# A change to a kernel

A Trainium2 kernel in raw Bass. Each change is traced through the code before it is run; then its result is given, and at the end why.

## The kernel

This version passes the check below. Parts that the changes do not touch are left out, as marked.

~~~python
from contextlib import ExitStack
import concourse.bass as bass
from concourse import mybir
ALU = mybir.AluOpType
ACT = mybir.ActivationFunctionType
AX = mybir.AxisListType
F32 = mybir.dt.float32
BF16 = mybir.dt.bfloat16
I32 = mybir.dt.int32
P = 128
EPS = 1e-5
BIG = float(2.0 ** 100)
SLOPE = 0.2
NO_NODE = 20000
UNROLL = 32
# ... lines 16 to 21 stand in the diff
FINE = 256
LIN = 7
XW = 132
AW = 133
def gnn(nc, A, out):
    N, DF = A["x"].shape
    E = A["src"].shape[0]
    DE = A["edge_attr_64"].shape[1]
    H, C = A["att_src"].shape
    HID = A["L2_W1"].shape[1]
    G = -(-N // P)
    T = -(-E // P)
    FULL = N // P
    TAIL = N - FULL * P
    STEPS = -(-(T + G - 1) // UNROLL) * UNROLL
    BODIES = STEPS // UNROLL
    CH = STEPS // P
    HI = G
    AC = SUB * HI
# ... lines 41 to 45 left out
    LAST = E - P
# ... lines 47 to 49 left out
    assert AC <= 512 and ASTEPS >= T + SG + 1 and (G - 1) % 3 == 0 and T <= 2048
    def dram(name, shape, dt):
        return nc.dram_tensor(name, shape, dt).ap()
    dst_pad = dram("dst_pad", [TP, P], I32)
    src_pad = dram("src_pad", [TP, P], I32)
    src_steps = dram("src_steps", [P, STEPS], I32)
# ... lines 56 to 61 stand in the diff
    tab_y1 = dram("tab_y1", [G * P, HID], F32)
    tab_y2 = dram("tab_y2", [G * P, HID], F32)
    tab_ps = dram("tab_ps", [G * P, P], F32)
    with ExitStack() as ctx:
        def sb(name, shape, dt=F32):
            return ctx.enter_context(nc.sbuf_tensor(name, shape, dt))
        def sem(name):
            return ctx.enter_context(nc.semaphore(name))
        X = sb("X", [P, G, P])
        ACC = sb("ACC", [P, G, AW])
        region = sb("region", [P, G * (XW + 2 * P)])
        TA = region[:, 0:G * XW].rearrange("p (g c) -> p g c", g=G)
        TB = region[:, G * XW:G * (XW + P)].rearrange("p (g c) -> p g c", g=G)
        TC = region[:, G * (XW + P):].rearrange("p (g c) -> p g c", g=G)
        region16 = region[:].bitcast(BF16)
        parts = region16[:, 0:G * 3 * P]
        acols = region16[:, G * 3 * P:G * 3 * P + 3 * P // SUB * AC].rearrange("p (b c) -> p b c", b=3)
        node_ad = sb("node_ad", [P, G, 2 * H])
        node_as = sb("node_as", [P, G, H])
        node_max = sb("node_max", [P, G, H])
        stat = sb("stat", [P, 4, G])
        count = sb("count", [P, G])
# ... lines 84 to 103 stand in the diff
        cmp = setup[:, 2 * VCH * P:3 * VCH * P]
        dg = setup[:, 3 * VCH * P:4 * VCH * P].rearrange("p (c v) -> p c v", c=VCH)
        first_i = setup[0:1, 4 * VCH * P:4 * VCH * P + T].bitcast(I32)
        first = setup[0:1, 0:T]
        vcol = sb("vcol", [P, 2, VCH])
        sidx = sb("sidx", [P, 5, CH])
# ... lines 110 to 117 stand in the diff
        for room in (ACC[:].rearrange("p g a -> p (g a)").bitcast(BF16), region16):
            LO.append(room[:, 0:4 * P].rearrange("p (k c) -> p k c", k=4))
# ... lines 120 to 138 stand in the diff
        p_self = tc[:, 2 * ACH * P + G * H:2 * ACH * P + 2 * G * H].rearrange("p (g h) -> p g h", g=G)
        flat = got[:].rearrange("p r w -> p (r w)")
        stage = flat[:, 0:LIN * P].rearrange("p (j c) -> p j c", j=LIN)
        xT = flat[:, LIN * P:2 * LIN * P].rearrange("p (j c) -> p j c", j=LIN)
        PS = ctx.enter_context(nc.psum_tensor("PS", [P, 8, 512], F32))
        ps_flat = PS[:].rearrange("p b c -> p (b c)")
        lin_in = ps_flat[:, 0:LIN * P].rearrange("p (j c) -> p j c", j=LIN)
        lin_o = ps_flat[:, 1024:1024 + LIN * 2 * P].rearrange("p (j c) -> p j c", j=LIN)
        s_in = sem("inputs_landed")
# ... lines 148 to 160 left out
        s_steps = sem("step_tables_written")
# ... lines 162 to 164 left out
        s_slot = sem("gather_slot_free")
# ... lines 166 to 174 left out
        s_tabw = sem("table_written")
# ... lines 176 to 189 left out
        class Pass:
            def __init__(self, name):
                self.idx = [sem(f"{name}_indices_landed{i}") for i in range(UNROLL // QUARTER)]
                self.got = [sem(f"{name}_gathered{i}") for i in range(RING)]
                self.d = sem(f"{name}_onehot_ready")
                self.seg = sem(f"{name}_segment_sums_ready")
                self.done = sem(f"{name}_step_done")
        main, fall = Pass("edge"), Pass("fallback")
        s_d, s_seg, s_done = main.d, main.seg, main.done
# ... lines 199 to 202 left out
        s_dT = sem("onehot_transposed")
        s_dTc = sem("onehotT_stored")
        s_ex = sem("expanded")
# ... lines 206 to 219 stand in the diff
        ag16 = sb("ag16", [P, ACH], mybir.dt.int16)
        BATCHES = STEPS // BATCH
        IN_BODY = UNROLL // BATCH
        def free(ap, w):
            return ap.unsqueeze(2).to_broadcast([P, ap.shape[1], w])
        def across(ap, n):
            return ap.unsqueeze(1).to_broadcast([P, n, ap.shape[1]])
        def part_table(w):
            return parts[:, 0:G * 3 * w].rearrange("p (g k c) -> p g k c", g=G, k=3)
        def at_start(i, k, n):
# ... lines 230 to 235 stand in the diff
            for j in range(3):
                group(0, j)
            with eng.Fori(1, (G - 1) // 3) as i:
                for j in range(3):
                    group(i, j)
            group((G - 1) // 3, 0)
        def choose(eng, d, dense, general):
            reg = eng.alloc_register(f"most_edges{d}")
            eng.load([reg], flag_i[0:1, 0:1])
            most = eng.snap(reg, min_val=0, max_val=1 << 24)
# ... lines 246 to 251 left out
        def _(sp):
# ... lines 253 to 257 left out
            for pad, lst, f in ((dst_pad, A["dst"], 0), (src_pad, A["src"], 1)):
                pf = pad.rearrange("t p -> (t p)")
                body = (T - 1) * P
                sp.dma_start(pf[0:body].rearrange("(a b) -> a b", b=P), lst[0:body].rearrange("(a b) -> a b", b=P)).then_inc(s_pad, 16)
                sp.dma_start(pad[T - 1:TP, :], fill[0:TP - T + 1, f, :]).then_inc(s_pad1, 16)
# ... lines 263 to 267 left out
            for n, w in enumerate(("gatT", "skipT", "WlT", "WrT")):
                sp.dma_start(wts[:, n, :], A[w]).then_inc(s_in, 16)
            sp.dma_start(wts[:, 4, 0:HID], A["L2_W1"]).then_inc(s_in, 16)
            sp.dma_start(wts[0:HID, 5, :], A["L2_W2"]).then_inc(s_in, 16)
            sp.dma_start(wts[:, 6, :], A["L3_W1"][0:P]).then_inc(s_in, 16)
            sp.dma_start(wts[:, 7, :], A["L3_W1"][P:2 * P]).then_inc(s_in, 16)
            sp.dma_start(wts[:, 8, :], A["L3_W2"]).then_inc(s_in, 16)
            sp.dma_start(wts[:, 9, :], A["L3_Wg"][0:P]).then_inc(s_in, 16)
# ... lines 276 to 282 stand in the diff
                sp.dma_start(rows[:, n, 0:row.shape[0]], row.partition_broadcast(P)).then_inc(s_in, 16)
            sp.wait_ge(s_tix, 3)
            with nc.allow_non_contiguous_dma(reason="small tables"):
                sp.dma_start(group_steps.rearrange("a (c p) -> p (a c)", p=P), tile_i[:, 0, :]).then_inc(s_steps, 16)
                sp.dma_start(base_steps.rearrange("a (c p) -> p (a c)", p=P), tile_i[:, 2, :]).then_inc(s_steps, 16)
                sp.wait_ge(s_atix, 2)
                sp.dma_start(asteps.rearrange("a (c p) -> p (a c)", p=P), ag16[:, :]).then_inc(s_steps, 16)
# ... lines 290 to 297 stand in the diff
                sp.wait_ge(s_tabr, n)
                sp.dma_start(tab.rearrange("(g p) f -> p g f", p=P), view).then_inc(s_tabw, 16)
            def first_indices(S, p):
                if p:
                    sp.wait_ge(S.done, p * STEPS)
                for r in range(UNROLL // QUARTER):
                    sp.dma_start(idx[:, r * QUARTER:(r + 1) * QUARTER], src_steps[:, r * QUARTER:(r + 1) * QUARTER]).then_inc(S.idx[r], 16)
            def refresh(S, p, i, r):
                sp.wait_ge(S.done, i * UNROLL + (r + 1) * QUARTER)
                at = (i - p * BODIES + 1) * UNROLL + r * QUARTER
                sp.dma_start(idx[:, r * QUARTER:(r + 1) * QUARTER], src_steps[:, bass.ds(at, QUARTER)]).then_inc(S.idx[r], 16)
# ... lines 309 to 326 left out
            def column_body(p, i, peeled, last):
                part = ABODY[p] // (UNROLL // QUARTER)
                at, behind = (part - 1, 1) if p == 0 else (part // 2, 2)
# ... lines 330 to 349 left out
            def dense(d):
                def load(i, j):
                    n = d * G + 3 * i + j
                    if not (isinstance(i, int) and i == 0):
                        sp.wait_ge(s_dmm, n - 2)
                    at = (3 * i + j) * (P // SUB) + 1
                    sp.dma_start(acols[:, j, :].rearrange("p (g c) -> p g c", g=P // SUB), adj[:, bass.ds(at, P // SUB), :]).then_inc(s_aload[j], 16)
                sp.wait_ge(s_parts, d + 1)
                dense_groups(sp, load)
            for d, (tab, view) in enumerate(((tab_x, X[:, :, :]), (tab_y1, Y), (tab_y2, Y))):
                write_table(2 + d, tab, view)
                sp.wait_ge(s_tabw, 16 * (2 + d))
                if d == 0:
# ... lines 363 to 390 stand in the diff
            sp.wait_ge(s_out, 32)
        @block.gpsimd
        def _(pool):
            nc.gpsimd.memset(fill[:, 0, :], NO_NODE).then_inc(s_fill, 1)
            nc.gpsimd.memset(fill[:, 1, :], 0).then_inc(s_fill, 1)
            nc.gpsimd.memset(ident[:], 0.0).then_inc(s_pool, 1)
            exact = dict(allow_small_or_imprecise_dtypes=True)
            nc.gpsimd.iota(iota[:], [[1, P]], base=0, channel_multiplier=0, **exact).then_inc(s_iota, 1)
            nc.gpsimd.iota(iota16[:], [[1, AC]], base=0, channel_multiplier=0, **exact).then_inc(s_iota, 1)
            nc.gpsimd.iota(sidx[:, 0, 0:CH], [[P, CH]], base=0, channel_multiplier=1, **exact).then_inc(s_iota, 1)
            nc.gpsimd.iota(atile[:, 0, :], [[P, ACH]], base=0, channel_multiplier=1, **exact).then_inc(s_iota, 1)
            nc.gpsimd.iota(vcol[:, 0, :], [[SUB * P, VCH]], base=SUB, channel_multiplier=SUB, **exact).then_inc(s_iota, 1)
            nc.gpsimd.iota(srow, [[1, VCH * P]], base=1, channel_multiplier=0, **exact).then_inc(s_iota, 1)
# ... lines 404 to 408 left out
            def tile_gather(cc, index):
                for f, pad in enumerate((dst_pad, src_pad)):
                    if cc >= 2:
                        pool.wait_ge(s_tf, 2 * (cc - 2) + f + 1)
                    nc.gpsimd.indirect_dma_start(
                        out=tile_rows[:, cc % 2, f, :], out_offset=None, in_=pad,
                        in_offset=bass.IndirectOffsetOnAxis(ap=index, axis=0)).then_inc(s_trow[2 * (cc % 2) + f], 16)
# ... lines 416 to 420 left out
            def gathers(S, p, tab, w, written):
                pool.wait_ge(s_tabw, 16 * written)
                def body(i, first):
                    for k in range(UNROLL):
                        r = k // QUARTER
                        if k % QUARTER == 0:
                            pool.wait_ge(S.idx[r], i * 16 + 16)
                        if not (first and p == 0 and k < RING):
                            pool.wait_ge(S.done, i * UNROLL + k - RING + 1)
                        pool.sem_inc(s_slot, 1)
                        nc.gpsimd.indirect_dma_start(
                            out=got[:, k % RING, 0:w], out_offset=None, in_=tab,
                            in_offset=bass.IndirectOffsetOnAxis(ap=idx[:, k:k + 1], axis=0)).then_inc(S.got[k % RING], 16)
                body(p * BODIES, True)
                with pool.Fori(p * BODIES + 1, (p + 1) * BODIES) as i:
                    body(i, False)
            gathers(main, 0, tab_proj, XW, 1)
            gathers(main, 1, tab_proj, XW, 1)
            pool.wait_ge(s_flag, 1)
# ... lines 440 to 446 stand in the diff
            first = p * BODIES
            beside = ABODY[p] if sub else 0
            behind = eng is nc.scalar or (eng is nc.tensor and p == 1)
# ... lines 450 to 455 left out
            def body(i, peeled):
                for k in range(UNROLL):
                    if k % 16 == 0 and loads:
                        loads(i, k // 16)
                    if not behind:
                        adjacency(i, k)
                    for lag, fn in stages:
                        if k >= lag:
                            fn(i, k - lag)
                        elif not peeled:
                            fn(i - 1, k - lag + UNROLL)
                    if behind:
                        adjacency(i, k)
# ... lines 469 to 472 left out
            most = max(lag for lag, _ in stages)
# ... lines 474 to 479 left out
        def group_loader(eng, p, lag, name):
            regs = [eng.alloc_register(f"{name}{k}") for k in range(16)]
            def loads(i, n):
                eng.load(regs, gtab[0:1, bass.ds((i - p * BODIES) * UNROLL + 16 * n + 16 - lag, 16)])
            def group(k):
                return eng.snap(regs[(k + lag) % 16], min_val=0, max_val=G - 1)
            return loads, group, regs
        def small_loader(eng, p, name):
            regs = [eng.alloc_register(f"{name}{k}") for k in range(16)]
            def loads(i, n):
                eng.load(regs, atab[0:1, bass.ds(adjacency_step(p, i, 16 * n) + 16, 16)])
            def group(k):
                return eng.snap(regs[k % 16], min_val=0, max_val=SG)
# ... lines 493 to 498 left out
        LINEARS = (
# ... lines 500 to 511 left out
        def _(pe):
# ... lines 513 to 545 left out
            def segment_sum(S, w, rhs, ready, paired=False):
                base = BODIES if S is main else 0
                def fn(i, k):
                    ready(i, k)
                    if paired:
                        if k % 2 == 0 and not opens(1, i, k, 4):
                            pe.wait_ge(S.done, i * UNROLL + k - 2)
                    elif not opens(base // BODIES, i, k, 2):
                        pe.wait_ge(S.done, i * UNROLL + k - 1)
                    nc.tensor.matmul(sums_bank(k, w, paired), D[:, k % DRING, :], rhs(k), start=True, stop=True).then_inc(S.seg, 1)
                return fn
# ... lines 557 to 583 left out
                def fn(i, kb):
                    b = adjacency_step(p, i, kb)
                    g = small(kb)
                    pe.wait_ge(s_ahot, 2 * b + 2)
                    if not at_start(i, kb, 2):
                        pe.wait_ge(s_acp, b - 1)
                    nc.tensor.matmul(PS[:, bass.ds(((g + 1) & 3) + 2, 1), 0:AC].rearrange("p a c -> p (a c)"), zero16[:], KEY[p][:, kb % 4, :],
                                     start=True, stop=False, skip_group_check=True)
                    nc.tensor.matmul(PS[:, bass.ds((g & 3) + 2, 1), 0:AC].rearrange("p a c -> p (a c)"), LO[p][:, kb % 4, :], KEY[p][:, kb % 4, :],
                                     start=False, stop=False, skip_group_check=True).then_inc(s_amm, 1)
# ... lines 594 to 597 left out
            loads, group, regs = group_loader(pe, 1, 4, "peg")
            def expand_scores(i, k):
                if k % BATCH == 0:
# ... lines 601 to 604 left out
                    for j in range(BATCH):
                        mm = nc.tensor.matmul(PS[:, 1, j * 2 * H:(j + 1) * 2 * H], DT[:, j, :],
# ... lines 607 to 617 left out
            def dense(d, w):
                table = part_table(w)
                pe.wait_ge(s_parts, d + 1)
                def multiply(i, j):
# ... lines 622 to 625 left out
                    for h in range(HI):
                        mm = nc.tensor.matmul(PS[:, j, 0:3 * w], cols[:, :, h], table[:, h, :, :].rearrange("p k c -> p (k c)"),
                                              start=(h == 0), stop=(h == HI - 1))
                    mm.then_inc(s_dmm, 1)
# ... lines 630 to 634 left out
            nc.tensor.transpose(PS[0:1, 0, 0:P], flag[:, 0:1], ident[:]).then_inc(s_flagf, 1)
            pe.wait_ge(s_flag, 1)
            linear_after = {0: (1, 2, 3), 1: (), 2: (4, 5)}
            for d, w in enumerate((P, HID, HID)):
                choose(pe, d, lambda: dense(d, w),
# ... lines 640 to 668 stand in the diff
        def _(act):
            act.sem_inc(s_linX, 1)
            requests = [0]
            def serve(out_, in_, func, scale=1.0):
# ... lines 673 to 675 left out
            def linear(L):
                tab = LINEARS[L][0]
                act.wait_ge(s_linr, L + 1)
                with act.Fori(L * NL, (L + 1) * NL) as i:
                    act.wait_ge(s_linT, i + 1)
                    nc.scalar.copy(stage, tab[:, bass.ds((i - L * NL) * LIN, LIN), 0:P]).then_inc(s_linw, 1)
                    act.wait_ge(s_linT, i + 2)
                    act.wait_ge(s_linY, i + 1)
                    nc.scalar.copy(xT, lin_in).then_inc(s_linX, 1)
# ... lines 685 to 693 left out
            def store_onehotT(i, k):
# ... lines 695 to 707 left out
            def column_copier(p):
                loads, small, regs = small_loader(act, p, f"aca{p}_")
                def fn(i, kb):
                    b = adjacency_step(p, i, kb)
                    g = small(kb)
                    if not at_start(i, kb, 1):
                        act.wait_ge(s_acp, b)
                    act.wait_ge(s_amm, b + 1)
                    if not at_start(i, kb, 6):
                        act.wait_ge(s_adma[(kb - 6) % 8], adjacency_step(p, i, 0) * 2 + 16 * ((kb - 6) // 8 + 1))
                    nc.scalar.copy(astage[:, bass.ds((g + 7) & 7, 1), :].rearrange("p a c -> p (a c)"),
                                   PS[:, bass.ds(((g + 3) & 3) + 2, 1), 0:AC].rearrange("p a c -> p (a c)")).then_inc(s_acp, 1)
# ... lines 720 to 727 left out
            def weights(i, k):
                if k % BATCH == 0:
# ... lines 730 to 734 left out
                    nc.scalar.activation(p4[:, slot], z4[:, slot, 2], ACT.Exp).then_inc(s_p, 1)
# ... lines 736 to 743 left out
            serve(TA[:, :, 0:P], TA[:, :, 0:P], ACT.Tanh)
            norm()
            linear(3)
# ... lines 747 to 763 stand in the diff
            serve(TC, TC, ACT.Tanh)
            norm()
            norm()
        @block.vector
        def _(dve):
            v = nc.vector
            dve.sem_inc(s_linO, 2)
# ... lines 771 to 773 left out
            def link(ins):
                chain[0] += 1
                ins.then_inc(s_chain, 1)
                dve.wait_ge(s_chain, chain[0])
# ... lines 778 to 781 left out
            def linear():
                L = linears[0]
# ... lines 784 to 792 left out
                        ins = v.tensor_tensor(o, o, y, ALU.add) if mode == "add" else v.tensor_copy(o, y)
                        ins.then_inc(s_linO, 2 // len(outs))
                dve.wait_ge(s_linO, 2 * (L + 1) * NL + 2)
            def layernorm(Z, scratch):
# ... lines 797 to 804 left out
                link(v.tensor_tensor(Z, Z, free(stat[:, 3, :], P), ALU.mult))
            def row(n, w=P):
                return across(rows[:, n, 0:w], G)
# ... lines 808 to 813 stand in the diff
                link(v.tensor_scalar(nident[:, h, :], ident[:], -BIG, None, ALU.mult))
            dve.wait_ge(s_dst, 32)
            link(v.tensor_copy(first, first_i))
            dve.sem_inc(s_vrow, 1)
# ... lines 818 to 822 left out
            dve.sem_inc(s_vrow, 1)
# ... lines 824 to 845 left out
            def tile_columns(first_c, chunks, convert, outs):
                lo, hi = 2 * first_c, 2 * (first_c + chunks)
                for n in range(lo, hi + 2):
# ... lines 849 to 854 left out
                    if n >= lo + 2:
                        m = n - 2
                        dve.wait_ge(s_tt, m + 1)
                        at = (m - lo) // 2 * P
                        v.tensor_copy(outs[m % 2][:, at:at + P], PS[:, 2 + m % 2, 0:P]).then_inc(s_tc, 1)
# ... lines 860 to 865 stand in the diff
            def column_or_place(c, b, f):
                if f == 0:
                    return v.tensor_scalar(tile_f[:, b, 0, :], tile_rows[:, b, 0, :], atile[:, 3, c:c + 1], None, ALU.subtract)
                return v.tensor_copy(tile_f[:, b, 1, :], tile_rows[:, b, 1, :])
            tile_columns(CH, ACH, column_or_place, (akey, alo))
# ... lines 871 to 877 left out
            def onehot(S, p):
                def fn(i, k):
                    if k % BATCH == 0:
                        g = i * UNROLL + k
                        if S is main and p == 0:
                            if not at_start(i, k, DRING):
                                dve.wait_ge(s_max, g + BATCH - DRING)
                        elif S is main:
                            if not opens(1, i, k, DRING):
                                dve.wait_ge(S.seg, g - STEPS + BATCH - DRING)
                        elif not at_start(i, k, DRING):
                            dve.wait_ge(S.seg, g + BATCH - DRING)
                        at, slot = (i - p * BODIES) * UNROLL + k, k % DRING
                        v.tensor_tensor(D[:, slot:slot + BATCH, :], across(iota[:], BATCH), free(dloc[:, bass.ds(at, BATCH)], P),
                                        ALU.is_equal).then_inc(S.d, BATCH)
# ... lines 893 to 907 left out
            loads, group, regs = group_loader(dve, 0, 6, "dvg")
# ... lines 909 to 930 left out
                def fn(i, kb):
                    b = adjacency_step(p, i, kb)
                    if kb % 2 == 0 and not at_start(i, kb, 4):
                        dve.wait_ge(s_amm, b - 2)
                    v.tensor_scalar(LO[p][:, kb % 4, :], iota16[:, 0:P], alo[:, bass.ds(b, 1)], None, ALU.is_equal).then_inc(s_ahot, 1)
                    v.tensor_scalar(KEY[p][:, kb % 4, :], iota16[:], akey[:, bass.ds(b, 1)], None, ALU.is_equal).then_inc(s_ahot, 1)
# ... lines 937 to 952 left out
            def add_sums(S, w, group, paired=False):
                def fn(i, k):
                    g = i * UNROLL + k
                    if not paired:
                        dve.wait_ge(S.seg, g + 1 - (STEPS if S is main else 0))
                    elif k % 2 == 0:
                        dve.wait_ge(S.seg, g + 2 - STEPS)
                    if not at_start(i, k, 1):
                        dve.wait_ge(S.done, g)
                    a = ACC[:, bass.ds(group(k), 1), 0:w].rearrange("p a c -> p (a c)")
                    v.tensor_tensor(a, a, sums_bank(k, w, paired), ALU.add).then_inc(S.done, 1)
                return fn
# ... lines 965 to 1023 left out
            def neighbour_sums(d, V, w):
# ... lines 1025 to 1045 left out
                most = dve.alloc_register(f"most_edges{d}")
# ... lines 1047 to 1073 left out
            dve.sem_inc(s_tabr, 1)
            neighbour_sums(2, Y, HID)
            dve.wait_ge(s_tabw, 16 * 4)
# ... lines 1077 to 1080 left out
            link(v.tensor_tensor(TC[:, :, 0:HID], hid, free(dinv[:], HID), ALU.mult))
            linear()
            link(v.tensor_tensor(ta, ta, row(5), ALU.add))
            link(v.scalar_tensor_tensor(out=X[:], in0=ta, scalar=0.0, in1=X[:], op0=ALU.max, op1=ALU.add))
            layernorm(X[:], TC)
# ... lines 1086 to 1102 stand in the diff
            link(v.tensor_tensor(TC, free(count[:], P), row(7), ALU.mult))
            link(v.tensor_tensor(ta, ta, TC, ALU.add))
            link(v.tensor_tensor(ta, ta, free(rcount[:], P), ALU.mult))
            linear()
# ... lines 1107 to 1127 left out
def kernel(**inputs):
# ... lines 1129 to 1132 left out
    arrays, A = {}, {}
# ... lines 1134 to 1137 left out
    for key, a in arrays.items():
        A[key[3:]] = nc.dram_tensor(key, a.shape, mybir.dt.from_np(a.dtype), kind="ExternalInput").ap()
# ... lines 1140 to 1143 left out
~~~

## The check

Each version is built for the chip and then run in the instruction-level simulator with its race detector on. The run must end, and the outputs must be finite and agree with the reference within bounds. A version can fail by a data race, a semaphore race, a deadlock, NaN or inf, wrong values, a read of memory that it has not written, or a refusal by the build. The simulator fills memory that was never written with NaN and refuses most reads of bytes that still belong to an earlier tile. The race detector takes semaphore waits and drains, with what follows from them, as order. Queue order serves between TensorE's matmuls and transposes, except in the row-tile case below; on another engine it does not order a compute instruction's write after an earlier compute instruction's read, whatever the distance. It also counts as data races, when nothing orders them, two engines on one PSUM bank and 32-partition quadrant, reads included; two matmuls from different row tiles of one tiling mode into one bank and quadrant; and two Pool instructions in which different Q7 cores both read or both write the same 16 partitions, the cores being counted from each operand's start partition. A wait on an engine's compute instruction covers its earlier compute instructions. Most reads of SBUF or PSUM bytes last written under another tensor's name are refused, padding included.

## Change 1, to the kernel above

~~~diff
--- before.py
+++ after.py
@@ -16,6 +16,9 @@
 RING = 16
 DRING = 16
 BATCH = 4
+SLOTS = 32
+ROWS = 8
+WORK = 9536
 QUARTER = 8
 SUB = 8
 ABODY = (16, 32)
@@ -56,6 +59,7 @@
     group_steps = dram("group_steps", [1, STEPS], I32)
     asteps = dram("asteps", [1, ACH * P], mybir.dt.int16)
     base_steps = dram("base_steps", [1, STEPS], I32)
+    place_rows = dram("place_rows", [STEPS, P], BF16)
     adj = dram("adj", [P, SG + 1, AC], BF16)
     tab_proj = dram("tab_proj", [G * P, XW], F32)
     tab_x = dram("tab_x", [G * P, P], F32)
@@ -84,20 +88,40 @@
         rcount = sb("rcount", [P, G])
         dinv = sb("dinv", [P, G])
         dloc = sb("dloc", [P, STEPS])
-        srcs = sb("srcs", [P, STEPS], I32)
+        srcs = sb("srcs", [P, STEPS + UNROLL], I32)
         gtab = sb("gtab", [1, 16 + STEPS + UNROLL], I32)
         atab = sb("atab", [1, 16 + ACH * P + 32], mybir.dt.int16)
         iota = sb("iota", [P, P])
         ident = sb("ident", [P, P])
-        nident = sb("nident", [P, H, P], BF16)
         iota16 = sb("iota16", [P, AC], mybir.dt.float16)
         flag = sb("flag", [P, 2])
         flag_i = sb("flag_i", [1, 1], I32)
         ones = sb("ones", [P, P])
         wts = sb("wts", [P, 14, P])
         rows = sb("rows", [P, 12, P])
-        fill = sb("fill", [8, 2, P], I32)
-        astage = sb("astage", [P, 8, AC], BF16)
+        work = sb("work", [P, WORK])
+        class Room:
+            def __init__(self, space):
+                self.space, self.at = space, 0
+            def take(self, n, dt=F32):
+                words = n if dt in (F32, I32) else n // 2
+                a = self.space[:, self.at:self.at + words]
+                self.at += words
+                assert self.at <= self.space.shape[1], (self.at, self.space.shape)
+                return a if dt == F32 else a.bitcast(dt)
+        early = Room(work[:])
+        got = early.take(RING * XW).rearrange("p (r w) -> p r w", r=RING)
+        D = early.take(DRING * P).rearrange("p (r c) -> p r c", r=DRING)
+        astage = early.take(8 * AC, BF16).rearrange("p (k c) -> p k c", k=8)
+        nident = early.take(H * P, BF16).rearrange("p (h c) -> p h c", h=H)
+        tile_rows = early.take(4 * P, I32).rearrange("p (a b c) -> p a b c", a=2, b=2)
+        tile_f = early.take(4 * P).rearrange("p (a b c) -> p a b c", a=2, b=2)
+        place16 = early.take(2 * P, BF16).rearrange("p (a c) -> p a c", a=2)
+        fill = early.take(2 * P, I32)[0:8].rearrange("p (a c) -> p a c", a=2)
+        m4 = early.take(4 * H).rearrange("p (k h) -> p k h", k=4)
+        z4 = early.take(6 * BATCH * H).rearrange("p (a b j h) -> p a b j h", a=2, b=3, j=BATCH)
+        p4 = early.take(2 * BATCH * H).rearrange("p (a j h) -> p a j h", a=2, j=BATCH)
+        msg = early.take(4 * AW).rearrange("p (k w) -> p k w", k=4)
         setup = ACC[:].rearrange("p g a -> p (g a)")
         trow = setup[:, 0:VCH * P]
         pos = setup[:, VCH * P:2 * VCH * P]
@@ -110,8 +134,6 @@
         tile_i = sb("tile_i", [P, 3, CH], I32)
         atile = sb("atile", [P, 4, ACH])
         atile_i = sb("atile_i", [P, ACH], I32)
-        tile_rows = sb("tile_rows", [P, 2, 2, P], I32)
-        tile_f = sb("tile_f", [P, 2, 2, P])
         alo = TC.rearrange("p g c -> p (g c)")[:, 0:ACH * P]
         akey = TC.rearrange("p g c -> p (g c)")[:, ACH * P:2 * ACH * P]
         LO, KEY = [], []
@@ -120,19 +142,29 @@
             KEY.append(room[:, 4 * P:4 * P + 4 * AC].rearrange("p (k c) -> p k c", k=4))
         zero16 = sb("zero16", [P, P], BF16)
         idx = sb("idx", [P, UNROLL], I32)
-        got = sb("got", [P, RING, XW])
-        D = sb("D", [P, DRING, P])
-        DT = tile_f[:].rearrange("p a b c -> p (a b) c")
+        DT = tile_f.rearrange("p a b c -> p (a b) c")
         diag = setup[:, 2048:2048 + 4 * H * P].rearrange("p (k h e) -> p k h e", k=4, h=H)
         ND = setup[:, 4096:4096 + 8 * P // 2].bitcast(BF16).rearrange("p (k c) -> p k c", k=8)
-        m4 = sb("m4", [P, 4, H])
-        z4 = sb("z4", [P, 2, 3, BATCH, H])
-        p4 = sb("p4", [P, 2, BATCH, H])
-        msg = sb("msg", [P, 4, AW])
-        ef = sb("ef", [P, 8, DE])
-        efT = sb("efT", [DE, 2, P])
-        pre = sb("pre", [P, 2, P])
-        silu_out = sb("silu_out", [P, 2, P])
+        late = Room(work[:])
+        edge_got = late.take(SLOTS * P).rearrange("p (q j c) -> p q j c", j=BATCH, c=P)
+        ef = late.take(16 * DE).rearrange("p (q j f) -> p q j f", q=4, j=BATCH)
+        silu_out = late.take(4 * BATCH * P)
+        silu_low = late.take(2 * BATCH * P)
+        places = late.take(2 * ROWS * P, BF16).rearrange("p (b j e) -> p b j e", b=2, j=ROWS)
+        spare = Room(region[:, G * P // 2:G * XW])
+        silu_end = spare.take(2 * BATCH * P, BF16).rearrange("p (q j c) -> p q j c", q=2, j=BATCH)
+        efT = spare.take(2 * 2 * P).rearrange("p (q k e) -> p q k e", q=2, k=2)
+        hot = spare.take(16 * P, BF16).rearrange("p (q j c) -> p q j c", q=4, j=BATCH)
+        hotT = spare.take(2 * BATCH * P, BF16).rearrange("p (q j e) -> p q j e", q=2, j=BATCH)
+        def batches(flat_ap, n):
+            return flat_ap.rearrange("p (q j c) -> p q j c", q=n, j=BATCH)
+        def top_half(flat_ap):
+            return flat_ap.bitcast(BF16).rearrange("p (n two) -> p n two", two=2)[:, :, 1]
+        silu_top, low_top = batches(top_half(silu_out), 4), batches(top_half(silu_low), 2)
+        silu_out, silu_low = batches(silu_out, 4), batches(silu_low, 2)
+        dst_top = top_half(region[:, G * XW:G * (XW + P)]).rearrange("p (g c) -> p g c", g=G)
+        dst_mid = top_half(region[:, G * (XW + P):]).rearrange("p (g c) -> p g c", g=G)
+        dst_end = region[:, 0:G * P // 2].bitcast(BF16).rearrange("p (g c) -> p g c", g=G)
         tc = TC.rearrange("p g c -> p (g c)")
         Y = TB.rearrange("p g c -> p (g c)")[:, 0:G * HID].rearrange("p (g c) -> p g c", g=G)
         s0 = tc[:, 2 * ACH * P:2 * ACH * P + G * H].rearrange("p (g h) -> p g h", g=G)
@@ -206,14 +238,26 @@
         s_z = sem("logit_step")
         s_p = sem("weights_ready")
         s_msg = sem("messages_ready")
-        s_ef = [sem(f"edge_features_landed{i}") for i in range(8)]
+        s_ef = [sem(f"edge_features_landed{i}") for i in range(4)]
+        s_egot = [sem(f"edge_rows_gathered{i}") for i in range(SLOTS // BATCH)]
+        s_eidx = sem("edge_indices_ready")
         s_fT = sem("edge_features_transposed")
         s_fTc = sem("edge_featuresT_stored")
+        s_hotT = sem("edge_onehotT_ready")
+        s_sum = sem("edge_linear_ready")
         s_pre = sem("preactivation_ready")
         s_silu = sem("silu_ready")
+        s_low = sem("silu_remainder_ready")
+        s_end = sem("silu_end_ready")
+        s_hot = sem("edge_onehot_ready2")
+        s_eseg = sem("edge_sums_ready")
+        s_add = sem("edge_sums_added")
+        s_places = [sem(f"place_rows_landed{i}") for i in range(2)]
+        s_p16 = sem("place_rows_converted")
+        s_pw = [sem(f"place_rows_written{i}") for i in range(2)]
         s_out = sem("output_written")
         block = ctx.enter_context(nc.Block())
-        NW = 14 + 12
+        NW = 15 + 12
         x_in = A["x"]
         srow = setup[:, 4 * VCH * P + T:5 * VCH * P + T]
         junk = region16[:, 0:2048]
@@ -230,6 +274,36 @@
             return isinstance(i, int) and i == 0 and k < n
         def opens(p, i, k, n):
             return isinstance(i, int) and i == p * BODIES and k < n
+        def early_batch(i, q, n):
+            return isinstance(i, int) and i == 0 and q < n
+        def run_batches(eng, stages, loads=None):
+            most = max(lag for lag, _ in stages)
+            def body(i, peeled):
+                for q in range(IN_BODY):
+                    if loads and q % 4 == 0:
+                        loads(i, q // 4)
+                    for lag, fn in stages:
+                        if q >= lag:
+                            fn(i, q - lag)
+                        elif not peeled:
+                            fn(i - 1, q - lag + IN_BODY)
+            body(0, True)
+            with eng.Fori(1, BODIES) as i:
+                body(i, False)
+            if most and loads:
+                loads(BODIES, 0)
+            for q in range(most):
+                for lag, fn in stages:
+                    if q < lag:
+                        fn(BODIES - 1, q - lag + IN_BODY)
+        PLACE = (0, 2, 1, 3)
+        def edge_sum(q):
+            b = 6 * (q % 2)
+            return PS[:, b:b + 2, 0:2 * P]
+        def edge_sum_step(q, j):
+            return PS[:, 6 * (q % 2) + j % 2, (j // 2) * P:(j // 2 + 1) * P]
+        def halves(ap):
+            return ap.rearrange("p (h k) c -> p h (k c)", h=2)
         def adjacency_step(p, i, kb):
             return p * BODIES * ABODY[0] + (i - p * BODIES) * ABODY[p] + kb
         def dense_groups(eng, group):
@@ -276,7 +350,8 @@
             sp.dma_start(wts[:, 10, :], A["L3_Wt"][0:P]).then_inc(s_in, 16)
             sp.dma_start(wts[:, 11, :], A["L3_Wg"][P:2 * P]).then_inc(s_in, 16)
             sp.dma_start(wts[:, 12, :], A["L3_Wt"][P:2 * P]).then_inc(s_in, 16)
-            sp.dma_start(wts[0:DE, 13, :], A["L3_W1"][2 * P:2 * P + DE]).then_inc(s_in, 16)
+            for h in range(2):
+                sp.dma_start(wts[h * DE:(h + 1) * DE, 13, :], A["L3_W1"][2 * P:2 * P + DE]).then_inc(s_in, 16)
             for n, b in enumerate(("L0_bias", "att_src", "att_dst", "L1_b", "L2_b1", "L2_b2", "L3_b1", "L3_b2",
                                    "L3_bg", "L3_bt", "gamma", "beta")):
                 row = A[b].rearrange("h c -> (h c)") if len(A[b].shape) == 2 else A[b]
@@ -290,8 +365,11 @@
             sp.wait_ge(s_steps, 48)
             sp.dma_start(gtab[:, 16:16 + STEPS], group_steps).then_inc(s_gtab, 16)
             sp.dma_start(atab[:, 16:16 + ACH * P], asteps).then_inc(s_gtab, 16)
+            for c in range(CH):
+                sp.wait_ge(s_p16, c + 1)
+                sp.dma_start(place_rows[c * P:(c + 1) * P, :], place16[:, c % 2, :]).then_inc(s_pw[c % 2], 16)
             sp.wait_ge(s_tc, 2 * CH)
-            sp.dma_start(src_steps, srcs[:, :]).then_inc(s_steps, 16)
+            sp.dma_start(src_steps, srcs[:, 0:STEPS]).then_inc(s_steps, 16)
             sp.wait_ge(s_steps, 64)
             sp.wait_ge(s_gtab, 32)
             def write_table(n, tab, view):
@@ -363,28 +441,34 @@
                     sp.wait_ge(s_flag, 1)
                 choose(sp, d, lambda: dense(d), lambda: refresh_all(fall, d))
             write_table(5, tab_ps, TA[:, :, 0:P])
-            first_indices(main, 2)
+            for b in range(2):
+                sp.wait_ge(s_pw[b], 16 * ((CH + 1 - b) // 2))
+            sp.wait_ge(s_tabw, 16 * 5)
             base_regs = [sp.alloc_register(f"base{k}") for k in range(16)]
-            def features(i, half, first):
-                sp.load(base_regs, base_steps[0:1, bass.ds((i - 2 * BODIES) * UNROLL + 16 * half, 16)])
-                for k in range(16 * half, 16 * half + 16):
-                    base = sp.snap(base_regs[k % 16], min_val=0, max_val=LAST)
-                    if not (first and k < 8):
-                        sp.wait_ge(s_done, i * UNROLL + k - 7)
-                    sp.dma_start(ef[:, k % 8, :], A["edge_attr_64"][bass.ds(base, P), :]).then_inc(s_ef[k % 8], 16)
-                    if k % 8 == 7 and not (first and k == 7):
-                        r = k // 8 - 1
-                        if r < 0:
-                            refresh(main, 2, i - 1, UNROLL // QUARTER - 1)
-                        elif not (isinstance(i, int) and i == 3 * BODIES - 1):
-                            refresh(main, 2, i, r)
-            for half in range(2):
-                features(2 * BODIES, half, True)
-            with sp.Fori(2 * BODIES + 1, 3 * BODIES - 1) as i:
-                for half in range(2):
-                    features(i, half, False)
-            for half in range(2):
-                features(3 * BODIES - 1, half, False)
+            place_list = place_rows.rearrange("s e -> (s e)")
+            def features(i, q):
+                n = i * IN_BODY + q
+                if not early_batch(i, q, 4):
+                    sp.wait_ge(s_fT, n - 3)
+                for j in range(BATCH):
+                    base = sp.snap(base_regs[(q % 4) * BATCH + j], min_val=0, max_val=LAST)
+                    sp.dma_start(ef[:, q % 4, j, :], A["edge_attr_64"][bass.ds(base, P), :]).then_inc(s_ef[q % 4], 16)
+            def place_load(i, q):
+                b = q // 2 % 2
+                if not early_batch(i, q, 4):
+                    sp.wait_ge(s_hotT, i * IN_BODY + q - 2)
+                sp.dma_start(places[:, b].rearrange("p j e -> p (j e)"),
+                             place_list[bass.ds((i * UNROLL + q * BATCH) * P, ROWS * P)].partition_broadcast(P)).then_inc(s_places[b], 16)
+            def edge_inputs(i):
+                for q in range(IN_BODY):
+                    if q % 4 == 0:
+                        sp.load(base_regs, base_steps[0:1, bass.ds(i * UNROLL + q * BATCH, 16)])
+                    if q % 2 == 0:
+                        place_load(i, q)
+                    features(i, q)
+            edge_inputs(0)
+            with sp.Fori(1, BODIES) as i:
+                edge_inputs(i)
             sp.wait_ge(s_tabr, 6)
             sp.dma_start(out[0:FULL * P].rearrange("(g p) f -> p g f", p=P), X[:, 0:FULL, :]).then_inc(s_out, 16)
             sp.dma_start(out[FULL * P:N].unsqueeze(1), X[0:TAIL, FULL:G, :]).then_inc(s_out, 16)
@@ -440,7 +524,21 @@
             for d, (tab, w) in enumerate(((tab_x, P), (tab_y1, HID), (tab_y2, HID))):
                 pool.wait_ge(s_tabw, 16 * (2 + d))
                 choose(pool, d, lambda: pool.sem_inc(s_slot, 1), lambda: gathers(fall, d, tab, w, 2 + d))
-            gathers(main, 2, tab_ps, P, 5)
+            pool.wait_ge(s_tabw, 16 * 5)
+            pool.wait_ge(s_eidx, IN_BODY)
+            def edge_rows(i, first):
+                for q in range(IN_BODY):
+                    if not first:
+                        pool.wait_ge(s_pre, (i - 1) * IN_BODY + q + 1)
+                        pool.wait_ge(s_eidx, i * IN_BODY + q + 1)
+                    pool.sem_inc(s_slot, 1)
+                    for j in range(BATCH):
+                        nc.gpsimd.indirect_dma_start(
+                            out=edge_got[:, q, PLACE[j], :], out_offset=None, in_=tab_ps,
+                            in_offset=bass.IndirectOffsetOnAxis(ap=idx[:, q * BATCH + j:q * BATCH + j + 1], axis=0)).then_inc(s_egot[q], 16)
+            edge_rows(0, True)
+            with pool.Fori(1, BODIES) as i:
+                edge_rows(i, False)
         def landed(eng, S, i, k):
             eng.wait_ge(S.got[k % RING], i * (16 * UNROLL // RING) + 16 * (k // RING + 1))
         def run_pass(eng, p, stages, loads=None, sub=(), subloads=None):
@@ -640,29 +738,44 @@
                        lambda: run_pass(pe, d, ((0, segment_sum(fall, w, lambda k: got[:, k % RING, 0:w], gathered_ready)),)))
                 for L in linear_after[d]:
                     linear(L)
-            loads, group, regs = group_loader(pe, 2, 1, "pem")
-            def transpose_both(i, k):
-                g = (i - 2 * BODIES) * UNROLL + k
-                pe.wait_ge(s_ef[k % 8], (i - 2 * BODIES) * (16 * UNROLL // 8) + 16 * (k // 8 + 1))
-                if not (isinstance(i, int) and i == 2 * BODIES and k < 2):
-                    pe.wait_ge(s_fTc, g - 1)
-                pe.wait_ge(s_d, i * UNROLL + k + 1)
-                pe.wait_ge(s_dTc, BATCHES + g - 1)
-                nc.tensor.transpose(PS[:, k % 2, 0:P], D[:, k % DRING, :], ident[:]).then_inc(s_dT, 1)
-                nc.tensor.transpose(PS[0:DE, 2 + k % 2, 0:P], ef[:, k % 8, :], ident[:]).then_inc(s_fT, 1)
-            def edge_linear(i, k):
-                g = (i - 2 * BODIES) * UNROLL + k
-                pe.wait_ge(s_dTc, BATCHES + g + 1)
-                pe.wait_ge(s_fTc, g + 1)
-                if not (isinstance(i, int) and i == 2 * BODIES and k < 2):
-                    pe.wait_ge(s_pre, g - 1)
-                o = PS[:, 4 + k % 2, 0:P]
-                nc.tensor.matmul(o, DT[:, k % 2, :], TB[:, bass.ds(group(k), 1), :].rearrange("p a c -> p (a c)"), start=True, stop=False)
-                nc.tensor.matmul(o, efT[:, k % 2, :], wts[0:DE, 13, :], start=False, stop=True).then_inc(s_ex, 1)
-            def silu_ready(i, k):
-                pe.wait_ge(s_silu, (i - 2 * BODIES) * UNROLL + k + 1)
-            run_pass(pe, 2, ((0, transpose_both), (1, edge_linear),
-                             (3, segment_sum(main, P, lambda k: silu_out[:, k % 2, :], silu_ready))), loads)
+            loads, group, regs = group_loader(pe, 0, BATCH, "pem")
+            def transpose_features(i, q):
+                n = i * IN_BODY + q
+                pe.wait_ge(s_ef[q % 4], i * 128 + 64 * (q // 4 + 1))
+                if not early_batch(i, q, 2):
+                    pe.wait_ge(s_fTc, n - 1)
+                for k in range(2):
+                    mm = nc.tensor.transpose(PS[:, 2 + q % 2, k * P:(k + 1) * P], ef[:, q % 4, 2 * k:2 * k + 2, :].rearrange("p j f -> p (j f)"), ident[:])
+                mm.then_inc(s_fT, 1)
+            def edge_linear(i, q):
+                n = i * IN_BODY + q
+                pe.wait_ge(s_fTc, n + 1)
+                pe.wait_ge(s_hotT, n + 1)
+                if not early_batch(i, q, 2):
+                    pe.wait_ge(s_silu, n - 1)
+                for j in range(BATCH):
+                    h = j % 2
+                    nc.tensor.matmul(edge_sum_step(q, j), efT[h * DE:(h + 1) * DE, q % 2, j // 2, :], wts[h * DE:(h + 1) * DE, 13, :],
+                                     start=j < 2, stop=False, skip_group_check=True)
+                for j in range(BATCH):
+                    o, g = edge_sum_step(q, j), group(q * BATCH + j)
+                    for part in (dst_top, dst_mid, dst_end):
+                        mm = nc.tensor.matmul(o, hotT[:, q % 2, j, :], part[:, bass.ds(g, 1), :].rearrange("p a c -> p (a c)"),
+                                              start=False, stop=part is dst_end, skip_group_check=True)
+                mm.then_inc(s_sum, 1)
+            def edge_segments(i, q):
+                n = i * IN_BODY + q
+                pe.wait_ge(s_end, n + 1)
+                pe.wait_ge(s_hot, n + 1)
+                if not early_batch(i, q, 2):
+                    pe.wait_ge(s_add, BATCH * (n - 1))
+                for j in range(BATCH):
+                    o = PS[:, 4 + q % 2, j * P:(j + 1) * P]
+                    nc.tensor.matmul(o, hot[:, q % 4, j, :], silu_top[:, q % 4, PLACE[j], :], start=True, stop=False)
+                    nc.tensor.matmul(o, hot[:, q % 4, j, :], low_top[:, q % 2, PLACE[j], :], start=False, stop=False)
+                    mm = nc.tensor.matmul(o, hot[:, q % 4, j, :], silu_end[:, q % 2, PLACE[j], :], start=False, stop=True)
+                mm.then_inc(s_eseg, 1)
+            run_batches(pe, ((0, transpose_features), (1, edge_linear), (3, edge_segments)), loads)
             for L in (6, 7, 8):
                 linear(L)
         @block.scalar
@@ -747,17 +860,19 @@
             linear(4)
             norm()
             linear(5)
-            def store_featuresT(i, k):
-                g = (i - 2 * BODIES) * UNROLL + k
-                act.wait_ge(s_fT, g + 1)
-                act.wait_ge(s_ex, BATCHES + g - 1)
-                nc.scalar.copy(efT[:, k % 2, :], PS[0:DE, 2 + k % 2, 0:P]).then_inc(s_fTc, 1)
-            def silu(i, k):
-                g = (i - 2 * BODIES) * UNROLL + k
-                act.wait_ge(s_pre, g + 1)
-                act.wait_ge(s_seg, STEPS + g - 1)
-                nc.scalar.activation(silu_out[:, k % 2, :], pre[:, k % 2, :], ACT.Silu).then_inc(s_silu, 1)
-            run_pass(act, 2, ((0, store_onehotT), (0, store_featuresT), (2, silu)))
+            def store_features(i, q):
+                n = i * IN_BODY + q
+                act.wait_ge(s_fT, n + 1)
+                if not early_batch(i, q, 2):
+                    act.wait_ge(s_sum, n - 1)
+                nc.scalar.copy(efT[:, q % 2].rearrange("p k e -> p (k e)"), PS[:, 2 + q % 2, 0:2 * P]).then_inc(s_fTc, 1)
+            def silu(i, q):
+                n = i * IN_BODY + q
+                act.wait_ge(s_pre, n + 1)
+                if not early_batch(i, q, 4):
+                    act.wait_ge(s_eseg, n - 3)
+                nc.scalar.activation(halves(silu_out[:, q % 4]), edge_sum(q), ACT.Silu).then_inc(s_silu, 1)
+            run_batches(act, ((0, store_features), (1, silu)))
             for L in (6, 7, 8):
                 linear(L)
             serve(TB, TB, ACT.Sigmoid)
@@ -808,6 +923,7 @@
             v.memset(X[96:P, FULL:G, :], 0.0).then_inc(s_xpad, 1)
             link(v.memset(ones[:], 1.0))
             link(v.memset(gtab[:], 0))
+            link(v.memset(srcs[:, STEPS:STEPS + UNROLL], 0))
             link(v.memset(atab[:], 0))
             dve.wait_ge(s_iota, 7)
             for h in range(H):
@@ -860,6 +976,9 @@
                 dve.wait_ge(s_tc, hi)
             def local_or_source(c, b, f):
                 if f == 0:
+                    if c >= 2:
+                        dve.wait_ge(s_pw[b], 16 * (c // 2))
+                    v.tensor_scalar(place16[:, b, :], tile_rows[:, b, 0, :], sidx[:, 4, c:c + 1], None, ALU.subtract).then_inc(s_p16, 1)
                     return v.tensor_scalar(tile_f[:, b, 0, :], tile_rows[:, b, 0, :], sidx[:, 4, c:c + 1], None, ALU.subtract)
                 return v.tensor_copy(tile_f[:, b, 1, :], tile_rows[:, b, 1, :])
             tile_columns(0, CH, local_or_source, (dloc, srcs))
@@ -1086,17 +1205,53 @@
             linear()
             dve.sem_inc(s_tabr, 1)
             link(v.tensor_tensor(TB, TB, row(6), ALU.add))
+            v.tensor_copy(idx[:], srcs[:, 0:UNROLL]).then_inc(s_eidx, IN_BODY)
             link(v.memset(ACC[:], 0.0))
-            loads, group, regs = group_loader(dve, 2, 4, "dvm")
-            def preactivation(i, k):
-                g = (i - 2 * BODIES) * UNROLL + k
-                dve.wait_ge(s_ex, BATCHES + g + 1)
-                landed(dve, main, i, k)
-                if not (isinstance(i, int) and i == 2 * BODIES and k < 2):
-                    dve.wait_ge(s_silu, g - 1)
-                v.tensor_tensor(pre[:, k % 2, :], got[:, k % RING, 0:P], PS[:, 4 + k % 2, 0:P], ALU.add).then_inc(s_pre, 1)
-            run_pass(dve, 2, ((0, onehot(main, 2)), (2, preactivation), (4, add_sums(main, P, group))), loads)
-            dve.wait_ge(s_done, 3 * STEPS)
+            link(v.tensor_tensor(TC, TB, dst_top, ALU.subtract))
+            dve.wait_ge(s_tabw, 16 * 5)
+            link(v.tensor_tensor(dst_end, TC, dst_mid, ALU.subtract))
+            loads, group, regs = group_loader(dve, 0, 4 * BATCH, "dvm")
+            def onehot_rows(i, q):
+                n, b = i * IN_BODY + q, q // 2 % 2
+                dve.wait_ge(s_places[b], i * 32 + 16 * (q // 4 + 1))
+                if not early_batch(i, q, 2):
+                    dve.wait_ge(s_sum, n - 1)
+                v.tensor_scalar(hotT[:, q % 2].rearrange("p j e -> p (j e)"),
+                                places[:, b, (q % 2) * BATCH:(q % 2 + 1) * BATCH, :].rearrange("p j e -> p (j e)"),
+                                sidx[:, 0, 0:1], None, ALU.is_equal).then_inc(s_hotT, 1)
+            def preactivation(i, q):
+                n = i * IN_BODY + q
+                dve.wait_ge(s_sum, n + 1)
+                dve.wait_ge(s_egot[q], 64 * i + 64)
+                v.tensor_tensor(edge_sum(q), halves(edge_got[:, q]), edge_sum(q), ALU.add).then_inc(s_pre, 1)
+                v.tensor_copy(idx[:, q * BATCH:(q + 1) * BATCH], srcs[:, bass.ds((i + 1) * UNROLL + q * BATCH, BATCH)]).then_inc(s_eidx, 1)
+            def remainder(i, q):
+                n = i * IN_BODY + q
+                dve.wait_ge(s_silu, n + 1)
+                if not early_batch(i, q, 2):
+                    dve.wait_ge(s_eseg, n - 1)
+                v.tensor_tensor(silu_low[:, q % 2], silu_out[:, q % 4], silu_top[:, q % 4], ALU.subtract).then_inc(s_low, 1)
+            def remainder_end(i, q):
+                dve.wait_ge(s_low, i * IN_BODY + q + 1)
+                v.tensor_tensor(silu_end[:, q % 2], silu_low[:, q % 2], low_top[:, q % 2], ALU.subtract).then_inc(s_end, 1)
+            def edge_onehot(i, q):
+                if not early_batch(i, q, 4):
+                    dve.wait_ge(s_eseg, i * IN_BODY + q - 3)
+                v.tensor_tensor(hot[:, q % 4], across(iota[:], BATCH), free(dloc[:, bass.ds(i * UNROLL + q * BATCH, BATCH)], P),
+                                ALU.is_equal).then_inc(s_hot, 1)
+            def add_step(j):
+                def fn(i, q):
+                    n = i * IN_BODY + q
+                    if j == 0:
+                        dve.wait_ge(s_eseg, n + 1)
+                    if not (j == 0 and early_batch(i, q, 1)):
+                        dve.wait_ge(s_add, BATCH * n + j)
+                    a = ACC[:, bass.ds(group(q * BATCH + j), 1), 0:P].rearrange("p a c -> p (a c)")
+                    v.tensor_tensor(a, a, PS[:, 4 + q % 2, j * P:(j + 1) * P], ALU.add).then_inc(s_add, 1)
+                return fn
+            run_batches(dve, ((4, add_step(0)), (0, onehot_rows), (4, add_step(1)), (1, preactivation), (4, add_step(2)),
+                              (2, remainder), (4, add_step(3)), (2, edge_onehot), (2, remainder_end)), loads)
+            dve.wait_ge(s_add, STEPS)
             link(v.tensor_copy(TC, sums))
             dve.wait_ge(s_tabw, 16 * 5)
             linear()
~~~

### Trace

1. Hunks in order.
- Constants: SLOTS, ROWS, WORK. New DRAM `place_rows` [STEPS, P] BF16.
- SBUF: `srcs` grows by UNROLL columns. `got`, `D`, `astage`, `nident`, `tile_rows`, `tile_f`, `fill`, `m4`, `z4`, `p4`, `msg` and new `place16` move into `work` (early). The late views of `work` are `edge_got`, `ef`, `silu_out`, `silu_low`, `places`. `silu_end`, `efT`, `hot`, `hotT` lie in `region` (spare), and `dst_top/mid/end` are BF16 views of `region`.
- Semaphores: several added, and NW becomes 15 + 12.
- Helpers: `run_batches`, `edge_sum` (banks 0,1 or 6,7), `halves`.
- SP: second copy of weight 13 at partition 64, place-row stores, batched edge loads.
- Pool: `edge_rows`. PE: transposes in banks 2,3, sums in 0,1,6,7, segments in 4,5. ACT: `store_features`, `silu`. DVE: `place16`, dst split, nine batch stages.

2. Sizes. `spare` has G*(132-64) = 68G words. It takes 512 + 512 + 1024 + 512 = 2560, so G must be at least 38. `AC <= 512` gives G ≤ 64, and `(G-1) % 3 == 0` allows 40. The defining shapes are not printed; G = 40 serves as the example, with H = 4 (from `diag` filling 2048..4096). Early: 2112+2048+1280+256+512+512+128+256+16+96+32+532 = 7780. Late: 4096+1024+2048+1024+1024 = 9216. Both are under 9536. Work is 38144 bytes and the removed tensors are about 35.7 KB, so growth is small.

3. Weights count. Old: 4 + 10 = 14 DMAs. New: 15. `NW = 15 + 12` matches.

4. `place16`. Chunk c waits `s_pw[b]` ≥ 16*(c//2): c=2 waits 16 (chunk 0), c=3 waits 16 on the other semaphore, c=4 waits 32. SP stores c after `s_p16` ≥ c+1. Both increments are ordered, and the final SP waits are ceil(CH/2) and CH//2 stores. Does bf16 damage the comparison? Integers 0..127 are exact and out-of-group values round to out-of-group values. Does `tile_rows` get freed early? The second reader follows on DVE and carries the later increment, which covers the first.

5. Late views over early bytes. `edge_got` covers `got`, `D`. Pool waits `s_tabw` 80 and `s_eidx` 8. Table 5 is written after DVE's `sem_inc(s_tabr, 1)`, after its linear was consumed. `ef` and `places` are loaded after the same wait on SP. Could `silu_out` (5120..7168) overwrite `place16` (6720..6848) while it is being stored? ACT's silu depends on `s_pre`, hence on `s_ef`, which SP issues after its `s_pw` waits. Closed. All views carry the name `work`, so no name is crossed.

6. `region`. `dst_end` overwrites the start of TA, whose table DMA must be read out first: `dve.wait_ge(s_tabw, 16 * 5)` stands before it. `hotT` follows on DVE; `efT` follows `s_fT`, after `s_ef`. `dst_mid` is the top half of TC = TB - `dst_top`, linked. PE reads the three after `s_hotT`, later on DVE. Three truncated or rounded bf16 parts cover 24 bits, and the one-hot is exact.

7. SP loops. Features n waits `s_fT` ≥ n-3, so transpose n-4 (same slot) is done. Per body each `s_ef` gets 2*64 = 128: `i * 128 + 64 * (q // 4 + 1)` fits, and all four DMAs are required together. Places: n even, buffer last used by n-4 and n-3; the wait is `s_hotT` ≥ n-2. Buffer counts per body are 32, as waited. The last slice is q=6: 24+8 = 32 steps, in bounds.

8. Pool. Batch (i,q) waits `s_pre` (i-1)*8+q+1, which is the reader of the slot eight earlier. `s_eidx`: start 8, preactivation m makes 9+m; batch n needs m=n-8, value n+1, as waited. Idx overwrite follows `s_egot[q]` ≥ 64i+64, so the gathers have finished with their indices. The last refill reads `srcs` up to STEPS+32, cleared by the new memset.

9. Group registers. PE lag 4: the load at q=0 holds steps -4..11; batch -1 uses registers 0..3 and batch 2 uses 12..15. DVE lag 16: the load holds 16n-16..16n-1, matching batches q-4. The tail `loads(BODIES, 0)` stays inside gtab.

10. PE row tiles. Are `efT[0:64]` and `efT[64:128]` products sent to one bank? `h = j % 2` and the bank is `6*(q%2) + j % 2`. Row tile 0 goes only to banks 0 or 6, row tile 64 only to 1 or 7. j=0 and j=1 start; j=2 and j=3 find cleared bits and overwrite their columns. The three full-height matmuls then accumulate; they are another tiling mode, while the race rule names different row tiles of one mode. The operands share start partitions (0 or 64), as the array needs. For the two transposes, partitions 0-63 hold j=2k and 64-127 hold j=2k+1, matching h.

11. Slot order. Step 1 is in bank 1 column block 0, so flat slot 2; step 2 is slot 1: `PLACE = (0, 2, 1, 3)` agrees. The add reads one SBUF and one PSUM input, legal on DVE, and writes fp32.

12. Bank hand-over. Edge sum n+2 waits `s_silu` ≥ n+1, after DVE and ACT finish n. Transpose bank waits `s_fTc` n-1. Segment bank waits `s_add` 4(n-1), all of batch n-2. DVE adds n in bank 4+q%2 while PE writes the other. The three start/stop groups per column block close before the next start, so cleared bits do no harm. Linear used banks 0-5; DVE and ACT finished before `s_ef` or `s_fTc` releases PE.

13. SBUF reuse. `silu_out` has 4 slots, wait `s_eseg` n-3; DVE's reads precede that through `s_end`. `silu_low` and `silu_end` have 2 slots, `s_eseg` n-1. `hot` has 4, n-3. `hotT` has 2, `s_sum` n-1; `efT` likewise. DVE's read then rewrite of `silu_low` is ordered through `s_end` and `s_eseg`. ACC adds wait `s_add` 4n+j, so read-after-write holds; the first follows the linked memset.

14. Deadlock at middle trip m. DVE add(m-4) needs segments(m-4), PE trip m-1, which needs end(m-4) from DVE trip m-2. Rows(m) needs linear(m-2). Preactivation(m-1) needs PE trip m, which needs hotT(m-1) and silu(m-3). Remainder(m-2) needs silu(m-2), needing preactivation(m-2) from trip m-1. All point backwards. First trips skip only early waits; in `i - 1` calls q is at least 4, so no negative wait arises. The tail runs the remaining lags in the same order.

15. `hotT` compares with `sidx[:, 0, 0:1]`, iota equal to p. Whether left-out lines rewrite that row is not visible. After the loop `s_add` STEPS precedes reuse of TC, ACC and the stages.

16. Weighing. No fault stands. The riskiest access is the pair of row tiles accumulating under later full-height matmuls; `PS[:, 6 * (q % 2) + j % 2, ...]` keeps each row tile in its own bank. Residual doubt lies in the unseen `sidx` lines and the mixed tile heights. The version is expected to pass.

Verdict before the run: it passes the check (chance of passing: 77 in 100).

### Result

The version passed the check. It also gave the right result on a Trainium2 chip.

## Why change 1 passed

A near version failed with a semaphore race:

~~~text
SemaphoreRace: DVE (I-21851) waits for semaphore $238 place_rows_written >= 16, which can be met by SP (I-101) (incremented it to 16) and also by SP (I-103) (incremented it to 32): on hardware the wait may pass after either.
~~~

From that version to this one (the hunks that bear on the fault; 6 others are left out):

~~~diff
--- before.py
+++ after.py
@@ -255,5 +255,5 @@
         s_places = [sem(f"place_rows_landed{i}") for i in range(2)]
         s_p16 = sem("place_rows_converted")
-        s_pw = sem("place_rows_written")
+        s_pw = [sem(f"place_rows_written{i}") for i in range(2)]
         s_out = sem("output_written")
         block = ctx.enter_context(nc.Block())
@@ -361,5 +368,5 @@
             for c in range(CH):
                 sp.wait_ge(s_p16, c + 1)
-                sp.dma_start(place_rows[c * P:(c + 1) * P, :], place16[:, c % 2, :]).then_inc(s_pw, 16)
+                sp.dma_start(place_rows[c * P:(c + 1) * P, :], place16[:, c % 2, :]).then_inc(s_pw[c % 2], 16)
             sp.wait_ge(s_tc, 2 * CH)
             sp.dma_start(src_steps, srcs[:, 0:STEPS]).then_inc(s_steps, 16)
@@ -435,5 +442,7 @@
                 choose(sp, d, lambda: dense(d), lambda: refresh_all(fall, d))
             write_table(5, tab_ps, TA[:, :, 0:P])
-            sp.wait_ge(s_pw, 16 * CH)
+            for b in range(2):
+                sp.wait_ge(s_pw[b], 16 * ((CH + 1 - b) // 2))
+            sp.wait_ge(s_tabw, 16 * 5)
             base_regs = [sp.alloc_register(f"base{k}") for k in range(16)]
             place_list = place_rows.rearrange("s e -> (s e)")
@@ -967,5 +978,5 @@
                 if f == 0:
                     if c >= 2:
-                        dve.wait_ge(s_pw, 16 * (c - 1))
+                        dve.wait_ge(s_pw[b], 16 * (c // 2))
                     v.tensor_scalar(place16[:, b, :], tile_rows[:, b, 0, :], sidx[:, 4, c:c + 1], None, ALU.subtract).then_inc(s_p16, 1)
                     return v.tensor_scalar(tile_f[:, b, 0, :], tile_rows[:, b, 0, :], sidx[:, 4, c:c + 1], None, ALU.subtract)
~~~

The easiest place to break was the hand-over of `place16` from SP's stores to DVE. The near version counted every store on one `s_pw`, and DVE waited `16 * (c - 1)`. At c = 2 that is 16. SP can already have issued store 1, since DVE converts chunks 0 and 1 without waiting on `s_pw`. The message names this: `place_rows_written` >= 16 can be met by SP (I-101) or by SP (I-103), most likely stores 0 and 1. The Trainium skill's DMA page ("Why a DMA increments its semaphore by 16 and not by 1") gives the chip's reason: up to 16 engines each add their own part, so two transfers in flight can together reach 16 before the first has landed. DVE could then overwrite slot 0 while it is still being read.

Here `s_pw[c % 2]` gives each slot its own count, and DVE waits `s_pw[b]` for `16 * (c // 2)`. At c = 2 only store 0 can have raised `s_pw[0]`. The next store on it, store 2, waits `s_p16` >= 3, which DVE raises only after its own wait. So one store at most is in flight per semaphore. SP's final waits, `16 * ((CH + 1 - b) // 2)`, count all stores of each slot. The rule comes from the message and that page. The chip run was also right.

The trace in hindsight. The forecast was right. Step 4 decided it: its thresholds 16, 16 and 32 recount correctly, but "Both increments are ordered" never says why a partial count cannot mix: store 2 sits behind `s_p16` >= 3. Step 12 is false in "The three start/stop groups per column block": each block has one group of three matmuls, four blocks to a bank; the conclusion is unchanged. Step 5 is slightly off in "`edge_got` covers `got`, `D`": `edge_got` ends at word 4096 and `D` at 4160, so the last 64 words of `D` lie under `ef`, which SP loads after its own wait on `s_tabw`. Step 16 ranked the row tiles as riskiest, while the near version's message concerned `s_pw`. Step 15 rested on left-out `sidx` lines, step 2 on example shapes, and step 4's release of `tile_rows` on a left-out increment. The pass settles the `sidx` doubt and the mixed tile heights for these inputs, on the simulator and the chip.

To carry over. When DMA stores from a double buffer release its slots, check that no store which the wait does not count can be in flight on its semaphore before the counted stores have landed; one semaphore per slot does this, provided the next store on it is issued only after that wait or after the counted stores have landed.
